# A change to a kernel

A Trainium2 kernel in Tile. Each change is traced through the code before it is run; then its result is given, and at the end why.

## The inputs

The reference program's inputs, by name, type and shape:

~~~text
x: float32 [6250, 256]
src: int32 [100000]
dst: int32 [100000]
L0_gnn_W1: float32 [6, 256, 256]
L0_gnn_b1: float32 [6, 256]
L0_gnn_g1: float32 [6, 256]
L0_gnn_be1: float32 [6, 256]
L0_gnn_W2: float32 [6, 256, 256]
L0_gnn_b2: float32 [6, 256]
L0_gnn_g2: float32 [6, 256]
L0_gnn_be2: float32 [6, 256]
L0_mix_kln_weight: float32 [8, 1, 32]
L0_mix_kln_bias: float32 [8, 1, 32]
L0_mix_vln_weight: float32 [8, 1, 32]
L0_mix_vln_bias: float32 [8, 1, 32]
L0_ffn_Wr: float32 [256, 8]
L0_ffn_br: float32 [8]
L0_ffn_W1: float32 [8, 256, 256]
L0_ffn_b1: float32 [8, 256]
L0_ffn_g1: float32 [8, 256]
L0_ffn_be1: float32 [8, 256]
L0_ffn_m1: float32 [8, 256]
L0_ffn_v1: float32 [8, 256]
L0_ffn_W2: float32 [8, 256, 256]
L0_ffn_b2: float32 [8, 256]
L0_ffn_g2: float32 [8, 256]
L0_ffn_be2: float32 [8, 256]
L0_ffn_m2: float32 [8, 256]
L0_ffn_v2: float32 [8, 256]
L0_ffn_Wo: float32 [8, 256, 256]
L0_ffn_bo: float32 [8, 256]
~~~

## The kernel

This version passes the check below. Parts that the changes do not touch are left out, as marked.

~~~python
from contextlib import ExitStack
import concourse.bass as bass
import concourse.tile as tile
from concourse import mybir
from concourse.masks import make_identity
from concourse._compat import with_exitstack
F32 = mybir.dt.float32
F32R = mybir.dt.float32r
F16 = mybir.dt.float16
I32 = mybir.dt.int32
AF = mybir.ActivationFunctionType
ALU = mybir.AluOpType
# ... lines 13 to 15 left out
P = 128
N = 6250
NB = 49
NP = NB * P
LAST = N - (NB - 1) * P
D = 256
DH = 2
E = 100000
HEADS = 8
HC = D // HEADS
# ... lines 26 to 29 left out
CW = 512
NC = (N + CW - 1) // CW
MW = CW // P
# ... lines 33 to 40 left out
ND = 7
SPLIT = ND * CW
HG = CW // 2
DB = 4
QB = 4
NDB = SPLIT // DB
# ... lines 47 to 55 left out
PER = (CW - WIN) // STEP + 1
SPLIT_1 = SPLIT - HG
T_OF = {split: split // STEP - STEP for split in (SPLIT, SPLIT_1)}
# ... lines 59 to 61 left out
CH = 7
NCH = NB // CH
# ... lines 64 to 67 left out
def weave(*lists):
    lists = [x if isinstance(x, tuple) else (0.0, 1.0, x) for x in lists]
    at = sorted(
        (a + (b - a) * (i + 0.5) / len(x), n, i)
        for n, (a, b, x) in enumerate(lists) for i in range(len(x))
    )
    for _, n, i in at:
        lists[n][2][i]()
# ... lines 76 to 84 left out
):
    nc = tc.nc
    pin = tc.keep_in_program_order
    NL = gW1.shape[0]
    NE = fW1.shape[0]
# ... lines 90 to 101 left out
    gv = const.tile([P, 6, NL * DH], F32, name="gv")
# ... lines 103 to 109 left out
    most = const.tile([P, DH, NL], F32, name="most")
    uf = const.tile([P, NL * DH], F32, name="uf")
# ... lines 112 to 151 left out
    def statistics(pool, n, src_of, mv):
        st = pool.tile([P, CH, 6], F32, name="ln_st")
        for j in range(n):
            nc.vector.bn_stats(st[:, j, :], src_of(j))
            nc.vector.bn_aggr(mv[:, j, :], st[:, j, :])
# ... lines 157 to 161 left out
    def products(to, terms):
        todo = [(a[0], b[0]) for a, b in terms]
        todo += [(a[1], b[0]) for a, b in terms]
        todo += [(a[0], b[1]) for a, b in terms]
        for i, (a, b) in enumerate(todo):
            yield a, b, i == 0, i == len(todo) - 1
# ... lines 168 to 199 left out
    def nodes_of(c):
        return min(CW, N - c * CW)
# ... lines 202 to 215 left out
    class Entry:
# ... lines 217 to 219 left out
        def fetch(self, c):
            m = min(MW, NB - c * MW)
            self.xcs[c] = self.pool.tile([P, MW, D], F32, name="xc", bufs=self.ahead)
            by_block(nc.sync, x, c * MW, m, self.xcs[c])
        def split(self, c, eng):
            xc = self.xcs.pop(c)
            pool = self.pool
            m = min(MW, NB - c * MW)
            w = m * P
            mvs = lnv[:, c * MW : c * MW + m, :]
            statistics(pool, m, lambda j: xc[:, j, :], mvs)
            xn = pool.tile([P, MW, D], F32, name="xn", bufs=2)
            shift = pool.tile([P, MW], F32, name="ln_shift", bufs=2)
# ... lines 233 to 240 left out
            xt = pool.tile([P, DH, CW], F32, name="xt", bufs=2)
            xs = pool.tile([P, 2, DH, CW], F32R, name="xs", bufs=2)
            for h in range(DH):
                pt = self.bank("pt", [P, MW, P])
                for j in range(m):
                    nc.tensor.transpose(pt[:, j, :], xn[:, j, h * P : (h + 1) * P], ident)
                nc.scalar.copy(xt[:, h, :w], pt[:, :m, :].rearrange("p a b -> p (a b)"))
            nc.vector.tensor_copy(xs[:, 0, :, :w], xt[:, :, :w])
            low(eng, xs[:, 1, :, :w], xt[:, :, :w], xs[:, 0, :, :w])
            nc.sync.dma_start(xnT_d[:, :, c * CW : c * CW + w], xt[:, :, :w])
            self.parts[c] = xs
        def rows(self, c):
            m = min(MW, NB - c * MW)
            y = self.y_of(c, m)
            to_rows(
                w1, nodes_of(c), self.parts.pop(c), lambda: self.bank("pr", [P, 2, D]),
                lambda j0, m: y[:, j0 : j0 + m, :],
            )
            by_row(y_d, c * CW, nodes_of(c), y, nc.sync)
    with ExitStack() as first:
        cp = first.enter_context(tc.tile_pool(name="pre1", bufs=1))
        wk = first.enter_context(tc.tile_pool(name="pre2", bufs=2))
# ... lines 263 to 269 left out
        def edges_in(t, a, o, fill):
            nc.vector.memset(t[96:P, :], fill)
# ... lines 272 to 279 left out
        entry = Entry(
            wk, lambda name, shape: bank(name, shape, name, 2 if name == "pr" else 3),
            lambda c, m: wk.tile([P, MW, 2 * D], F16, name="yt"), EARLY,
# ... lines 283 to 289 left out
        def rows_of_parameters(arrays, v):
# ... lines 291 to 293 left out
            for i, a in enumerate(arrays):
# ... lines 295 to 306 left out
        def derived():
# ... lines 308 to 313 left out
            mb = wk.tile([P, 2, (NL - 1) * DH], F32, name="mb", bufs=1)
            for i in range(2):
                nc.scalar.activation(mb[:, i, :], gv[:, 4 + i, : (NL - 1) * DH], AF.Abs)
# ... lines 317 to 353 left out
            before = cp.tile([P, NG], F32, name="before")
# ... lines 355 to 483 left out
    def expert_parts(tile_of):
        def step(e, i, a):
            raw = tile_of([P, DH, D], F32, "eraw")
            nc.sync.dma_start(raw, a[e].rearrange("(k p) o -> p k o", p=P))
            parts = tile_of([P, 2, DH, D], F32R, "eparts")
            pin(nc.scalar.copy(parts[:, 0], raw))
            pin(low(nc.vector, parts[:, 1], raw, parts[:, 0]))
            nc.sync.dma_start(wf_d[e, i], parts.bitcast(F32))
        return [
            lambda e=e, i=i, a=a: step(e, i, a)
            for e in range(NE) for i, a in enumerate((fW1, fW2, fWo))
        ]
    def load_experts(pool):
        wf = pool.tile([P, NE, 3, 2, DH, D], F32R, name="wf")
        def load(e):
            for i in range(3):
                nc.sync.dma_start(wf[:, e, i].bitcast(F32), wf_d[e, i])
        return wf, [lambda e=e: load(e) for e in range(NE)]
    def experts(ctx, wf, rows_into):
# ... lines 503 to 527 left out
        def enter(c):
# ... lines 529 to 537 left out
            xf = wk.tile([P, DH, CW], F32, name="xf")
            xp = wk.tile([P, 2, DH, CW], F32R, name="xp")
# ... lines 540 to 569 left out
        def biases(c):
            m = sizes[c]
            acc, _, gate = held[c]
# ... lines 573 to 593 left out
        def stage(i, e, m, of, sc, sh, name):
            n = m * P
            to = wk.tile([P, 2, DH, CW], F32R, name=name, bufs=2 if i == 0 else 1)
            for o in range(DH):
                ph = ps.tile([P, CW], F32, name="ph", tag="ph", bufs=4)
# ... lines 599 to 606 left out
                r = wk.tile([P, CW], F32, name="fr", bufs=3)
                nc.scalar.activation(
                    r[:, :n], ph[:, :n], AF.Relu, bias=sh[:, col : col + 1], scale=sc[:, col : col + 1]
# ... lines 610 to 615 left out
        def second(c, e):
            held[c, e] = stage(1, e, sizes[c], held[c, e], s2, t2, "h2")
        def third(c, e):
            acc, _, gate = held[c]
            h2 = held.pop((c, e))
# ... lines 621 to 623 left out
                py = ps.tile([P, 2, D], F32, name="py", tag="py", bufs=2)
# ... lines 625 to 640 left out
        todo = [(c, e) for c in range(len(sizes)) for e in range(NE)]
        enter(0)
        first(*todo[0])
        first(*todo[1])
        for i, (c, e) in enumerate(todo):
# ... lines 646 to 649 left out
            second(c, e)
            if i + 2 < len(todo):
                first(*todo[i + 2])
# ... lines 653 to 656 left out
    def fast():
        a_d = dram.tile([ND, P, NB, CW], F16, name="a_d")
        zT_d = dram.tile([P, DH, NP], F32, name="zT_d")
        baseT_d = dram.tile([P, DH, NP], F32, name="baseT_d")
        with ExitStack() as outer:
# ... lines 662 to 664 left out
            wp = right.enter_context(tc.tile_pool(name="gw", bufs=1, side="right"))
            sm = right.enter_context(tc.tile_pool(name="gs", bufs=1, side="right"))
# ... lines 667 to 680 left out
            def some(shape, dtype, name):
                return mk.tile(shape, dtype, name=name, tag="some")
            iota_i = some([P, KEYS], I32, "iota_i")
# ... lines 684 to 688 left out
            class Short:
                def __init__(self):
                    a = some([P, 2, DH, D], F32, "wtmp")
                    b = some([P, 4, D], F32, "xtmp")
# ... lines 693 to 696 left out
                def tile(self, shape, dtype, name):
                    return self.parts[name]
            def first_weights(l):
                scaled_weights(l, w1, Short(), bank, nc.sync)
            def second_weights(l):
                w2 = wp.tile([P, 2, DH, D], F32R, name="w2")
                raw = some([P, DH, D], F32, "w2raw")
                nc.sync.dma_start(raw, gW2[l].rearrange("(k p) o -> p k o", p=P))
                pin(nc.scalar.copy(w2[:, 0], raw))
                pin(low(nc.vector, w2[:, 1], raw, w2[:, 0]))
                return w2
            def bn_affine(st, gamma, beta, l):
                mv = sm.tile([P, DH, 2], F32, name="bn_mv")
                for h in range(DH):
                    nc.vector.bn_aggr(mv[:, h, :], st[:, h, :, :].rearrange("p a b -> p (a b)"))
                cols = slice(l * DH, (l + 1) * DH)
                sc = sm.tile([P, DH], F32, name="bn_sc", bufs=2)
                sh = sm.tile([P, DH], F32, name="bn_sh", bufs=2)
                rstd_of(sc, mv[:, :, 1], eps_gnn)
                nc.vector.tensor_mul(sc, sc, gv[:, gamma, cols])
                nc.vector.tensor_mul(sh, sc, mv[:, :, 0])
                nc.vector.tensor_sub(sh, gv[:, beta, cols], sh)
                return sc, sh
# ... lines 720 to 727 left out
            def dense_steps(l, st, n0, w, i, blocks_of):
                acc = []
                def step(s):
                    if s == 0 and w == CW:
                        acc.extend(bank("acc", [P, w], "acc", 4) for _ in range(DH))
                    elif s == 0:
                        both = bank("acc2", [P, DH, HG])
                        acc.extend(both[:, h, :w] for h in range(DH))
                    a = blocks_of(s)
                    k = rows_in(s)
                    ends = (0, DH - 1) if w < CW else (None, None)
                    for h in range(DH):
                        for q in range(2):
                            c0 = q * D + h * P
                            nc.tensor.matmul(
                                acc[h], y[:k, s, c0 : c0 + P], a[:k, :],
                                start=s == 0 and q == 0 and ends[0] in (h, None),
                                stop=s == NB - 1 and q == 1 and ends[1] in (h, None),
                            )
                    if s == NB - 1:
                        for h in range(DH):
                            take(l, h, n0, n0 + w, acc[h])
                            nc.vector.bn_stats(st[:, h, i, :], zb[:, h, n0 : n0 + w])
                return [lambda s=s: step(s) for s in range(NB)]
# ... lines 752 to 755 left out
            def sparse_steps(l, st, i0, split):
                steps = []
                cuts = groups_of(split)
                first_of = [STEP * t - BEFORE for t in cuts]
                def group(j):
# ... lines 761 to 779 left out
                    def begin():
                        acc.extend(bank("sacc", [P, CW], "sacc", 2) for _ in range(DH))
                        o = head * P - c0
                        put(y[:, head, :], wide[:, 3 * P - o : 3 * P - o + CW], 0, P, start=True)
# ... lines 784 to 786 left out
                    def finish():
                        for h in range(DH):
# ... lines 789 to 795 left out
                            nc.vector.bn_stats(st[:, h, i0 + j, :], zb[:, h, own0:own1])
                    def step(t):
                        if t == tiles[0]:
                            begin()
                        g = gp.tile([P, 2 * D], F16, name="g")
                        nc.gpsimd.indirect_dma_start(
                            out=g, out_offset=None, in_=y_d,
                            in_offset=bass.IndirectOffsetOnAxis(
                                ap=srcT[:, t - TB : t - TB + 1], axis=0
                            ),
                        )
                        hot = op.tile([P, WIN], F16, name="hot", bufs=16)
                        nc.vector.tensor_scalar(
                            hot, iota, dloc[:, t - TB : t - TB + 1], None, ALU.is_equal
                        )
                        put(g, hot, STEP * t - BEFORE - c0, P, stop=t == tiles[-1])
                        if t == tiles[-1]:
                            finish()
                    return [lambda t=t: step(t) for t in tiles]
                for j in range(len(cuts) - 1):
                    steps += group(j)
                return steps
            def build_steps(n0, w, tile_of, pb_of):
                a = []
                def step(b):
                    if b == 0:
                        a.append(tile_of())
                    c = n0 // DB + QB * b
                    both = some([P, P + KEYS, QB], F16, "both")
                    lo, ky = both[:, :P, :], both[:, P:, :]
                    nc.vector.tensor_tensor(
                        lo, iota4[:, :P, :], loT[:, None, c : c + QB].to_broadcast([P, P, QB]),
                        ALU.is_equal,
                    )
                    nc.vector.tensor_tensor(
                        ky, iota4, keyT[:, None, c : c + QB].to_broadcast([P, KEYS, QB]),
                        ALU.is_equal,
                    )
                    for u0 in range(0, QB, 2):
                        pb = pb_of("pb", [P, 2, KEYS])
                        for u in range(2):
                            nc.tensor.matmul(
                                pb[:, u, :], lo[:, :, u0 + u], ky[:, :, u0 + u], start=True, stop=True
                            )
                        c0 = (QB * b + u0) * DB
                        nc.scalar.copy(
                            a[0][:, :, c0 : c0 + 2 * DB].rearrange("p s (u d) -> p s u d", u=2),
                            pb.rearrange("p u (d s) -> p s u d", d=DB),
                        )
                    if b == w // (QB * DB) - 1:
                        v = min(w, P)
                        for m in range(n0, n0 + w, v):
                            part = a[0][:, m // P, m - n0 : m - n0 + v]
                            nc.vector.tensor_tensor(
                                part, part, eye[:, m % P : m % P + v], ALU.add
                            )
                return a, [lambda b=b: step(b) for b in range(w // (QB * DB))]
            def keep_steps(n0, w, tile_of, pieces=7):
                g0 = n0 % CW
                m = NB // pieces
                def step(i):
                    pin(nc.scalar.dma_start(
                        a_d[n0 // CW][:, i * m : i * m + m, g0 : g0 + w],
                        tile_of()[:, i * m : i * m + m, :],
                    ))
                return [lambda i=i: step(i) for i in range(pieces)]
            def split_chunk(r_pool, s_pool, n, of, l, sc, sh, n0):
                r = r_pool.tile([P, DH, CW], F32, name="r", tag="r", bufs=2)
                rs = s_pool.tile([P, 2, DH, CW], F32R, name="rs", tag="rs", bufs=3)
                with ExitStack() as urgent:
                    if n0 == 0:
                        urgent.enter_context(tc.high_priority())
                    for h in range(DH):
                        nc.scalar.activation(
                            r[:, h, :n], of[:, h, n0 : n0 + n], AF.Relu,
                            bias=sh[:, h : h + 1], scale=sc[:, h : h + 1],
                        )
                        if n0 == 0:
                            nc.vector.tensor_copy(rs[:, 0, h, :n], r[:, h, :n])
                    if n0 == 0:
                        for h in range(DH):
                            low(nc.vector, rs[:, 1, h, :n], r[:, h, :n], rs[:, 0, h, :n])
                if n0:
                    nc.vector.tensor_copy(rs[:, 0, :, :n], r[:, :, :n])
                    eng = nc.vector if n0 // CW % 4 == 1 else nc.gpsimd
                    low(eng, rs[:, 1, :, :n], r[:, :, :n], rs[:, 0, :, :n])
                return rs
            def second(l, w2, sc, sh, pool, out_of=None):
                st = sm.tile([P, DH, NC, 6], F32, name="st2")
                for c in range(NC):
                    n0, n = c * CW, nodes_of(c)
                    rs = split_chunk(pool, pool, n, zb, l, sc, sh, n0)
                    to = out_of() if out_of else zb[:, :, n0 : n0 + n]
                    for o in range(DH):
                        pz = bank("pz", [P, CW], "acc", 4)
                        by_matrix(pz[:, :n], [
                            (
                                [w2[:, q, h, o * P : (o + 1) * P] for q in range(2)],
                                [rs[:, q, h, :n] for q in range(2)],
                            )
                            for h in range(DH)
                        ])
                        col = l * DH + o
                        nc.scalar.activation(
                            to[:, o, :n], pz[:, :n], AF.Identity, bias=gv[:, 3, col : col + 1]
                        )
                        nc.vector.bn_stats(st[:, o, c, :], to[:, o, :n])
                    if out_of:
# ... lines 904 to 910 stand in the diff
                by_block(nc.scalar, x, c * MW, m, xm)
                for j in range(m):
                    pin(normalized(nc.vector, xm[:, j, :], xm[:, j, :], lnv[:, c * MW :, :], j))
                xh = xm[:, :m, :].rearrange("p t (h d) -> p (t h) d", d=HC)
                mean = sm.tile([P, MW * HEADS], F32, name="mean")
                nc.vector.tensor_reduce(mean[:, :nh], xh, AX.X, ALU.add)
                nc.vector.tensor_scalar_mul(mean[:, :nh], mean[:, :nh], 1.0 / HC)
# ... lines 918 to 925 stand in the diff
                nc.vector.tensor_scalar_add(mean[:, :nh], mean[:, :nh], MIX_EPS)
                nc.vector.reciprocal(mean[:, :nh], mean[:, :nh])
                nc.vector.memset(u[:, :, P : P + 1], 1.0)
                for h in range(P // HC):
                    heads = slice(h, None, P // HC)
                    nc.vector.tensor_tensor(
                        u[:, : m * DH, h * HC : (h + 1) * HC],
                        xh[:, heads, :],
                        mean[:, :nh][:, heads, None].to_broadcast([P, m * DH, HC]), ALU.mult,
                    )
                return u
            def mix_sums(c, u):
                m = min(MW, NB - c * MW)
                pm = bank("pm", [P, DH, MR + 1])
                for h in range(DH):
                    for j in range(m):
                        b = u[:, j * DH + h, :]
                        pin(nc.tensor.matmul(
                            pm[:, h, :MR], b[:, :P], b[:, :MR], start=j == 0, stop=j == m - 1
                        ))
                if c:
                    nc.vector.tensor_add(total, total, pm[:, :, :MR])
                else:
                    nc.vector.tensor_copy(total, pm[:, :, :MR])
            def mix_matrix():
                affine = some([P, 2, D], F32, "affine")
                for i, a in enumerate((vw, vb)):
                    nc.scalar.dma_start(
                        affine[:, i, :], a.rearrange("h o d -> (h o d)")[None, :].to_broadcast([P, D])
                    )
                two = some([P, 2, P], F32, "two")
                same, dg = two[:, 0, :], two[:, 1, :]
                nc.vector.memset(same, 0.0)
                for i in range(P // HC):
                    nc.vector.memset(same[i * HC : (i + 1) * HC, i * HC : (i + 1) * HC], 1.0)
                for h in range(DH):
                    cols = slice(h * P, (h + 1) * P)
                    sd = total[:, h, P : P + 1]
                    kw_h, kb_h = mixv[:, 0, h : h + 1], mixv[:, 1, h : h + 1]
                    nc.vector.tensor_scalar(dg, ident, sd, None, ALU.mult)
                    se = bank("se", [P, P])
                    nc.tensor.matmul(se, ones, dg, start=True, stop=True)
                    w = kvi[:, h, :]
                    nc.vector.tensor_scalar(w, total[:, h, :P], kw_h, None, ALU.mult)
                    nc.vector.scalar_tensor_tensor(w, se, kb_h, w, ALU.mult, ALU.add)
                    nc.vector.tensor_mul(w, w, affine[:, 0, cols])
                    cd = sm.tile([P, 2], F32, name="cd")
                    nc.vector.tensor_scalar(cd[:, 0:1], kb_h, float(N), None, ALU.mult)
                    nc.vector.scalar_tensor_tensor(
                        cd[:, 1:2], sd, kw_h, cd[:, 0:1], ALU.mult, ALU.add
                    )
                    nc.vector.scalar_tensor_tensor(
                        w, affine[:, 1, cols], cd[:, 1:2], w, ALU.mult, ALU.add
# ... lines 979 to 987 stand in the diff
                n0, n = c * CW, nodes_of(c)
                at = some([P, DH, CW], F32, "at")
                for h in range(DH):
                    pa = bank("pa", [P, CW])
                    pin(nc.tensor.matmul(
                        pa[:, :n], kvi[:, h, :], xt[:, h, :n], start=True, stop=True
                    ))
# ... lines 995 to 1026 stand in the diff
                n0 = 0
                ab = built()
                a, steps = build_steps(0, parts[0], lambda: ab[:, :, : parts[0]], bank)
                with tc.tile_pool(name="entry", bufs=1, side="right", reuse_waits="tile") as ep:
                    entry = Entry(
                        ep, lambda name, shape: bank(name, shape, "acc", 4),
                        lambda c, m: y[:, c * MW : c * MW + m, :], 3,
                    )
                    def enter(c):
                        if c < NC:
                            entry.split(c, nc.gpsimd)
                            if c + 3 < NC:
                                entry.fetch(c + 3)
                        if c > EARLY:
                            entry.rows(c - 1)
                    for c in range(EARLY, EARLY + 3):
                        entry.fetch(c)
                    weave(steps, [lambda c=c: enter(c) for c in range(EARLY, NC + 1)])
                zb = right.enter_context(
                    tc.tile_pool(name="z", bufs=1, side="right", reuse_waits="tile")
                ).tile([P, DH, NP], F32, name="zb")
                for i, w in enumerate(parts):
                    lists = [dense_steps(0, st, n0, w, i, lambda s, a=a: a[0][:, s, :])]
                    now = a
                    if i + 1 < len(parts):
                        v = parts[i + 1]
                        a, steps = build_steps(
                            n0 + w, v, (lambda: built()) if i else (lambda: ab[:, :, parts[0] :]),
                            lambda name, shape: bank(name, shape, "acc", 4),
                        )
                        lists.append((0.0, 0.9, steps))
                    if i == 1:
                        lists.append((0.0, 0.6, keep_steps(0, HG, lambda: ab)))
                    elif i:
                        lists.append((0.0, 0.6, keep_steps(n0, w, lambda t=now: t[0])))
                    m = round(len(sparse) * w / (SPLIT_1 - n0))
# ... lines 1063 to 1072 stand in the diff
            todo = expert_parts(some)
            for l in range(NL):
                if l:
                    st = sm.tile([P, DH, ND + len(groups_of(SPLIT)) - 1, 6], F32, name="st")
                    dense = []
                    for g in range(ND):
                        held = {}
                        def blocks_of(s, g=g, held=held):
                            if s % CH == 0:
                                held[0] = big.tile([P, CH, CW], F16, name="a", tag="big")
# ... lines 1083 to 1092 stand in the diff
                        for n0 in range(SPLIT_1, SPLIT, w):
                            a, steps = build_steps(
                                n0, w,
                                lambda: big.tile([P, NB, w], F16, name="abuf2", tag="big"),
                                bank,
# ... lines 1098 to 1116 stand in the diff
                    n0, n = c * CW, nodes_of(c)
                    rs = split_chunk(big, big, n, zb, l, sc, sh, n0)
                    s = n0 // P
                    to_rows(
                        w1, n, rs, lambda: bank("pr", [P, 2, D], "acc", 4),
                        lambda j0, m: y[:, s + j0 : s + j0 + m, :],
                    )
                    by_row(y_d, n0, n, y[:, s : s + (n + P - 1) // P, :], nc.sync)
            inner.close()
            wf, loads = load_experts(outer.enter_context(tc.tile_pool(name="fw", bufs=1)))
            with tc.tile_pool(name="end", bufs=2, reuse_waits="tile") as pool:
                def out_of():
# ... lines 1129 to 1135 stand in the diff
            sh5 = const.tile([P, DH], F32, name="sh5")
            sc, sh = bn_affine(st2, 4, 5, NL - 1)
            nc.vector.tensor_copy(sc5, sc)
            nc.vector.tensor_copy(sh5, sh)
            psums.close()
            right.close()
            def rows_into(wk, ps, c, b0, m, acc):
                n0, n = b0 * P, min(m * P, N - b0 * P)
                zt = wk.tile([P, DH, CW], F32, name="zt", bufs=1)
                nc.scalar.dma_start(zt[:, :, :n], zT_d[:, :, n0 : n0 + n])
                bt = wk.tile([P, DH, CW], F32, name="bt", bufs=1)
                nc.scalar.dma_start(bt[:, :, :n], baseT_d[:, :, n0 : n0 + n])
                by_block(nc.scalar, x, b0, m, acc)
                for h in range(DH):
                    nc.scalar.activation(
                        zt[:, h, :n], zt[:, h, :n], AF.Identity,
                        bias=sh5[:, h : h + 1], scale=sc5[:, h : h + 1],
                    )
                    nc.vector.tensor_add(zt[:, h, :n], zt[:, h, :n], bt[:, h, :n])
                for j0 in range(0, m, 2):
                    v = min(2, m - j0)
                    k = min(P, n - j0 * P)
                    px = ps.tile([P, 2, D], F32, name="px", tag="mx", bufs=2)
                    for u in range(v):
                        a = (j0 + u) * P
                        for h in range(DH):
                            nc.tensor.transpose(
                                px[:k, u, h * P : (h + 1) * P], zt[:, h, a : a + k], ident
                            )
                    nc.vector.tensor_add(
                        acc[:k, j0 : j0 + v, :], acc[:k, j0 : j0 + v, :], px[:k, :v, :]
                    )
            experts(outer, wf, rows_into)
    def general():
        x2_d = dram.tile([N, D], F32, name="x2_d")
        with ExitStack() as third:
            nodes = third.enter_context(tc.tile_pool(name="nodes", bufs=1))
            adj = dram.tile([NP, NP], F32, name="adj")
            base = dram.tile([NP, D], F32, name="base")
            hN = nodes.tile([P, NB, D], F32, name="hN")
            hT = nodes.tile([P, DH, NP], F32, name="hT")
            def to_features(psum, tag, c, src_of):
                for h in range(DH):
                    for j0, j1 in ((0, 4), (4, CH)):
                        pt = psum.tile([P, 4, P], F32, name="pt", tag=tag)
                        for j in range(j0, j1):
                            nc.tensor.transpose(pt[:, j - j0, :], src_of(j)[:, h * P : (h + 1) * P], ident)
                        n0 = c * CHW + j0 * P
                        to = hT[:, h, n0 : n0 + (j1 - j0) * P]
# ... lines 1185 to 1189 left out
            with ExitStack() as first:
                cp = first.enter_context(tc.tile_pool(name="first1", bufs=1))
                wk = first.enter_context(tc.tile_pool(name="first2", bufs=2))
# ... lines 1193 to 1199 left out
                for t, a, fill in ((sv, src, N + 1), (dv, dst, 0)):
                    nc.vector.memset(t, fill)
# ... lines 1202 to 1225 left out
                nc.gpsimd.affine_select(
                    out=weigh[:, Q - 1, :], in_=weigh[:, Q - 1, :], compare_op=ALU.is_gt, fill=1.0,
# ... lines 1228 to 1234 left out
                def scatter(g):
# ... lines 1236 to 1254 left out
                    for q in range(Q):
# ... lines 1256 to 1265 left out
                        for o in sent if g < EC // Q - 1 else []:
                            tc.declare_no_dep(d.ins, o.ins, reason="no place is in both")
                        sent.append(d)
                    before[:] = sent
                affine = cp.tile([P, 4, D], F32, name="affine")
                for i, a in enumerate((kw, kb, vw, vb)):
# ... lines 1272 to 1276 left out
                for i in range(P // HC):
                    nc.vector.memset(heads[i * HC : (i + 1) * HC, i * HC : (i + 1) * HC], 1.0)
# ... lines 1279 to 1290 left out
                def keys_values(c):
                    nh = CH * HEADS
                    xn = hN[:, c * CH : (c + 1) * CH, :].rearrange("p t (h d) -> p (t h) d", d=HC)
                    mean = wk.tile([P, nh], F32, name="mx_mean")
                    nc.vector.tensor_reduce(mean, xn, AX.X, ALU.add)
                    nc.vector.tensor_scalar_mul(mean, mean, 1.0 / HC)
                    kt = wk.tile([P, CH, D], F32, name="kt")
                    vt = wk.tile([P, CH, D], F32, name="vt")
                    kh = kt.rearrange("p t (h d) -> p (t h) d", d=HC)
                    vh = vt.rearrange("p t (h d) -> p (t h) d", d=HC)
                    nc.vector.tensor_tensor(
                        kh, xn, mean[:, :, None].to_broadcast([P, nh, HC]), ALU.subtract
# ... lines 1303 to 1306 left out
                    nc.scalar.activation(ss, ss, AF.Sqrt, scale=1.0 / (HC - 1))
                    nc.vector.tensor_scalar_add(ss, ss, MIX_EPS)
                    nc.vector.reciprocal(ss, ss)
                    nc.vector.tensor_mul(kh, kh, ss[:, :, None].to_broadcast([P, nh, HC]))
# ... lines 1311 to 1325 left out
                def attend(c):
                    xc = wk.tile([P, CH, D], F32, name="xc")
                    if c == NCH - 1:
                        nc.vector.memset(xc[96:P, CH - 1, :], 0.0)
                    rows_of(x, c, CH, xc)
                    for j in range(CH):
                        s = c * CH + j
                        po = psum.tile([P, D], F32, name="po", tag="pt")
                        for h in range(DH):
                            nc.tensor.matmul(
                                po[:, h * P : (h + 1) * P], hT[:, h, s * P : (s + 1) * P], kv[:, h, :],
                                start=True, stop=True,
                            )
                        nc.vector.tensor_add(xc[:, j, :], xc[:, j, :], hN[:, s, :])
                        nc.vector.tensor_add(xc[:, j, :], xc[:, j, :], po)
                    nc.sync.dma_start(
                        base[c * CHW : (c + 1) * CHW, :].rearrange("(t p) d -> p t d", p=P), xc
                    )
                rest = [lambda c=c: normalize(c) for c in range(NCH)]
                rest += [lambda c=c: keys_values(c) for c in range(NCH)]
# ... lines 1346 to 1350 left out
                rest.append(between)
                rest += [lambda c=c: attend(c) for c in range(NCH)]
                every = EC // Q // (len(rest) + 1)
                for g in range(EC // Q):
                    scatter(g)
                    if g % every == every - 1 and rest:
                        rest.pop(0)()
                for f in rest:
                    f()
            zp = third.enter_context(tc.tile_pool(name="zp", bufs=1))
            with ExitStack() as second:
                ap_ = second.enter_context(tc.tile_pool(name="adj_in", bufs=4))
                wp = second.enter_context(tc.tile_pool(name="gnn_w", bufs=2))
                wk = second.enter_context(tc.tile_pool(name="gnn_wk", bufs=2))
                acc_ps = second.enter_context(tc.tile_pool(name="gnn_acc", bufs=5, space=PSUM))
                psum = second.enter_context(tc.tile_pool(name="gnn_ps", bufs=3, space=PSUM))
                def valid(i):
                    return min(HW, N - i * HW)
                def bn_affine(st, gamma, beta, l):
                    mv = wk.tile([P, DH, 2], F32, name="bn_mv")
                    for h in range(DH):
                        nc.vector.bn_aggr(mv[:, h, :], st[:, h, :, :].rearrange("p a b -> p (a b)"))
                    cols = slice(l * DH, (l + 1) * DH)
                    sc = wk.tile([P, DH], F32, name="bn_sc")
                    sh = wk.tile([P, DH], F32, name="bn_sh")
                    rstd_of(sc, mv[:, :, 1], eps_gnn)
                    nc.vector.tensor_mul(sc, sc, gv[:, gamma, cols])
                    nc.vector.tensor_mul(sh, sc, mv[:, :, 0])
                    nc.vector.tensor_sub(sh, gv[:, beta, cols], sh)
                    return sc, sh
                for l in range(NL):
                    w1 = wp.tile([P, DH, D], F32, name="w1")
                    w2 = wp.tile([P, DH, D], F32, name="w2")
                    nc.scalar.dma_start(w1, gW1[l].rearrange("(k p) o -> p k o", p=P))
                    nc.scalar.dma_start(w2, gW2[l].rearrange("(k p) o -> p k o", p=P))
                    z = zp.tile([P, DH, NP], F32, name="z", tag="z")
                    st = wk.tile([P, DH, 2 * NCH, 6], F32, name="bn_st")
                    for g in range(NCH):
                        acc = [
                            [acc_ps.tile([P, HW], F32, name="acc") for _ in range(2)] for _ in range(DH)
# ... lines 1391 to 1403 left out
                        for i in range(2):
# ... lines 1405 to 1409 left out
                            for o in range(DH):
# ... lines 1411 to 1421 left out
                                nc.vector.bn_stats(st[:, o, b, :], z[:, o, n0 : n0 + valid(b)])
                    sc, sh = bn_affine(st, 1, 2, l)
                    st = wk.tile([P, DH, 2 * NCH, 6], F32, name="bn_st")
                    for b in range(2 * NCH):
                        n0 = b * HW
                        r = wk.tile([P, DH, HW], F32, name="relu")
                        for h in range(DH):
                            nc.scalar.activation(
                                r[:, h, :], z[:, h, n0 : n0 + HW], AF.Relu,
                                bias=sh[:, h : h + 1], scale=sc[:, h : h + 1],
                            )
                        for o in range(DH):
                            pz = psum.tile([P, HW], F32, name="pz", tag="pz")
                            for h in range(DH):
                                nc.tensor.matmul(
                                    pz, w2[:, h, o * P : (o + 1) * P], r[:, h, :],
# ... lines 1438 to 1443 left out
                            nc.vector.bn_stats(st[:, o, b, :], hT[:, o, n0 : n0 + valid(b)])
                    sc, sh = bn_affine(st, 4, 5, l)
                    last = l == NL - 1
                    for g in range(NCH):
                        for h in range(DH):
                            part = hT[:, h, g * CHW : (g + 1) * CHW]
                            nc.scalar.activation(
                                part, part, AF.Identity if last else AF.Relu,
                                bias=sh[:, h : h + 1], scale=sc[:, h : h + 1],
# ... lines 1453 to 1494 left out
def kernel(**inputs):
# ... lines 1496 to 1502 left out
    for name in _INS:
        a = _np.ascontiguousarray(inputs[name])
        arrays[f"in_{name}_dram"] = a
        args.append(nc.dram_tensor(f"in_{name}_dram", a.shape, _mybir.dt.from_np(a.dtype), kind="ExternalInput").ap())
    for i, (shape, dtype) in enumerate(_OUTS):
        dt = _mybir.dt.from_np(_np.dtype(dtype))
        args.append(nc.dram_tensor(f"out_{i}_dram", shape, dt, kind="ExternalOutput").ap())
# ... lines 1510 to 1514 left out
~~~

## The check

Each version is built for the chip and then run in the instruction-level simulator with its race detector on. The run must end, and the outputs must be finite and agree with the reference within bounds. A version can fail by a data race, a semaphore race, a deadlock, NaN or inf, wrong values, a read of memory that it has not written, or a refusal by the build. The simulator fills memory that was never written with NaN and refuses most reads of bytes that still belong to an earlier tile. Tile gives a tile its slot at its first write; tiles of one tag take their slots in the order in which the code first writes them, while other ready work may be reordered; a deadlock over slots is found when the kernel is built.

## Change 1, to the kernel above

~~~diff
--- before.py
+++ after.py
@@ -904,7 +904,7 @@
                         nc.scalar.dma_start(zT_d[:, :, n0 : n0 + n], to[:, :, :n])
                 return st
             MR = P + 1
-            def mix_rows(c):
+            def mix_rows(c, place):
                 m = min(MW, NB - c * MW)
                 nh = m * HEADS
                 xm = some([P, MW, D], F32, "xm")
@@ -918,8 +918,8 @@
                 nc.vector.tensor_tensor(
                     xh, xh, mean[:, :nh, None].to_broadcast([P, nh, HC]), ALU.subtract
                 )
-                u = some([P, MW * DH, P + 4], F32, "u")
-                sq = u.rearrange("p a b -> p (a b)")[:, : m * D].rearrange("p (a b) -> p a b", b=HC)
+                u = place.rearrange("p (a b) -> p a b", b=P + 4)
+                sq = place[:, : m * D].rearrange("p (a b) -> p a b", b=HC)
                 nc.scalar.activation(sq, xh, AF.Square)
                 nc.vector.tensor_reduce(mean[:, :nh], sq, AX.X, ALU.add)
                 nc.scalar.activation(mean[:, :nh], mean[:, :nh], AF.Sqrt, scale=1.0 / (HC - 1))
@@ -979,9 +979,9 @@
                     )
                     nc.vector.scalar_tensor_tensor(w, w, 1.0 / N, same, ALU.mult, ALU.mult)
                     nc.vector.tensor_add(w, w, ident)
-            def attend_load(c):
+            def attend_load(c, place):
                 n0, n = c * CW, nodes_of(c)
-                xt = some([P, DH, CW], F32, "xt")
+                xt = place[:, : DH * CW].rearrange("p (a b) -> p a b", b=CW)
                 nc.scalar.dma_start(xt[:, :, :n], xnT_d[:, :, n0 : n0 + n])
                 return xt
             def attend(c, xt):
@@ -995,32 +995,35 @@
                     nc.scalar.copy(at[:, h, :n], pa[:, :n])
                 nc.scalar.dma_start(baseT_d[:, :, n0 : n0 + n], at[:, :, :n])
             sums, atts = list(range(NC)), list(range(NC))
-            def prepare(k):
-                if sums:
-                    cs = [sums.pop(0) for _ in range(min(k, len(sums)))]
-                    us = [mix_rows(c) for c in cs]
-                    def work():
-                        for c, u in zip(cs, us):
-                            mix_sums(c, u)
-                        if not sums:
-                            mix_matrix()
-                else:
-                    cs = [atts.pop(0) for _ in range(min(k, len(atts)))]
-                    xts = [attend_load(c) for c in cs]
-                    def work():
-                        for c, xt in zip(cs, xts):
-                            attend(c, xt)
-                return work
+            LU = MW * DH * (P + 4)
+            def filler(k, place_of):
+                ready = []
+                def step(todo, load, work, i):
+                    if todo:
+                        c = todo.pop(0)
+                        ready.append((work, c, load(c, place_of(i))))
+                def steps(i):
+                    if sums:
+                        step(sums, mix_rows, mix_sums, i)
+                    else:
+                        step(atts, attend_load, attend, i)
+                def work():
+                    for f, c, u in ready:
+                        f(c, u)
+                return [lambda i=i: steps(i) for i in range(k)], work
+            def of_some(i):
+                return some([P, LU], F32, "fill")
             nc.scalar.dma_start(
                 y[:, : EARLY * MW, :],
                 y_d[: EARLY * CW, :].rearrange("(t p) d -> p t d", p=P),
             )
-            w2 = second_weights(0)
             parts = [P, P] + [HG] * ((SPLIT_1 - HG) // HG)
             n_sparse = len(groups_of(SPLIT_1)) - 1
             st = sm.tile([P, DH, len(parts) + n_sparse, 6], F32, name="st0")
             sparse = sparse_steps(0, st, len(parts), SPLIT_1)
-            work = []
+            fill1, work1 = filler(1, of_some)
+            fill2, work2 = filler(1, of_some)
+            w2s = []
             with tc.tile_pool(name="built", bufs=2) as bp:
                 def built():
                     return bp.tile([P, NB, HG], F16, name="abuf")
@@ -1063,10 +1066,13 @@
                     lists.append(sparse[:m])
                     del sparse[:m]
                     if i == len(parts) - 1:
-                        lists.append((0.5, 1.0, [lambda: work.append(prepare(3))]))
+                        lists.append([
+                            lambda: w2s.append(second_weights(0)), lambda: first_weights(1),
+                            *fill1, *fill2,
+                        ])
                     weave(*lists)
                     n0 += w
-            work.pop()()
+            work1()
             with tc.high_priority():
                 sc, sh = bn_affine(st, 1, 2, 0)
             big = inner.enter_context(tc.tile_pool(name="big", bufs=3))
@@ -1083,10 +1089,23 @@
                                 nc.sync.dma_start(held[0], a_d[g][:, s : s + CH, :])
                             return held[0][:, s % CH, :]
                         dense += dense_steps(l, st, g * CW, CW, g, blocks_of)
-                    w2s = []
                     other = [lambda: w2s.append(second_weights(l))]
+                    if l + 1 < NL:
+                        other.append(lambda: first_weights(l + 1))
                     other += todo[:6]
                     del todo[:6]
+                    if l >= NL - 2:
+                        if l == NL - 2:
+                            other.append(mix_matrix)
+                        plain = filler(3 + l % 2, of_some)
+                        other += [f for g in plain[0] for f in (g, plain[1])]
+                    wide_of = []
+                    def of_rs(i):
+                        if i == 0:
+                            wide_of.append(big.tile([P, 2, LU], F32, name="fills", tag="rs"))
+                        return wide_of[0][:, i, :]
+                    fill1, work1 = filler(2, of_rs)
+                    fill2, work2 = filler(2, of_some) if l + 1 < NL else ([], None)
                     rest = []
                     if l == 1:
                         w = HG // 4
@@ -1098,19 +1117,16 @@
                             )
                             rest += steps + keep_steps(n0, w, lambda a=a: a[0], 1)
                     weave(
-                        dense, (0.02, 1.0, sparse_steps(l, st, ND, SPLIT)), (0.1, 0.6, other),
-                        (0.0, 0.7, rest), (0.7, 0.9, [lambda: work.append(prepare(3))]),
-                    )
-                    w2 = w2s[0]
-                    work.pop()()
+                        dense, (0.02, 1.0, sparse_steps(l, st, ND, SPLIT)), (0.1, 0.9, other + fill1 + fill2),
+                        (0.0, 0.7, rest),
+                    )
+                    work1()
                     with tc.high_priority():
                         sc, sh = bn_affine(st, 1, 2, l)
                 if l == NL - 1:
                     break
-                work.append(prepare(2))
-                st2 = second(l, w2, sc, sh, big)
-                first_weights(l + 1)
-                work.pop()()
+                st2 = second(l, w2s.pop(), sc, sh, big)
+                work2()
                 with tc.high_priority():
                     sc, sh = bn_affine(st2, 4, 5, l)
                 for c in range(NC):
@@ -1129,7 +1145,7 @@
                     if loads:
                         loads.pop(0)()
                     return pool.tile([P, DH, CW], F32, name="zo")
-                st2 = second(NL - 1, w2, sc, sh, pool, out_of)
+                st2 = second(NL - 1, w2s.pop(), sc, sh, pool, out_of)
             for f in loads:
                 f()
             sc5 = const.tile([P, DH], F32, name="sc5")
~~~

### Trace

1. The diff, hunk by hunk.
- `mix_rows(c, place)`: `u` and `sq` become views of a passed buffer instead of a new `some` tile.
- `attend_load(c, place)`: `xt` becomes a view of the buffer.
- `prepare` becomes `filler(k, place_of)`, with `LU`, `of_some` and lists `ready`. The call of `mix_matrix()` when `sums` runs empty is gone.
- Layer 0: `second_weights(0)` and `first_weights(1)` move into the last weave, with `fill1` and `fill2` of one item each; `work1()` follows.
- Layers l >= 1: `first_weights(l + 1)` moves into `other`. For `l >= NL - 2` there is a `plain` filler, and at `l == NL - 2` a `mix_matrix`. `of_rs` takes a tile of tag `rs` in `big`. `fill1` and `fill2` have two items each.
- The weave spans change; `work1()` and `work2()` replace `work.pop()()`; `w2s.pop()` replaces `w2`.

2. Shapes of the views. `LU = MW * DH * (P + 4)` = 4·2·132 = 1056. `place.rearrange("p (a b) -> p a b", b=P + 4)` gives [128, 8, 132], the old shape of `u`. `sq` takes m·256, at most 1024 elements. `xt` takes `DH * CW` = 1024. All fit in 1056. `sq` is reduced into `mean` before the memset and the multiply rewrite the bytes as `u`, as in the old order. Closed by the unchanged lines between.

3. Tag `rs`. The new tile is [P, 2, 1056] F32, 8448 bytes, against [P, 2, 2, 512] F32R, 8192 bytes. `tc.tile_pool(name="big", bufs=3)` gives three slots, the same as `bufs=3` in `split_chunk`. Growth is 768 bytes in all, too small to sum. The tile is held from the weave to `work1()`, which is traced before `second` asks for its `rs` tiles. `of_rs(1)` is called only after `of_rs(0)` when items remain, so `wide_of[0]` exists. No hold crosses a request for `rs` that it could block.

4. Weights. Does `first_weights(1)` in layer 0 overwrite `w1` too early? Layer 0 uses it in `entry.rows`, traced in the weave before the loop over `parts`; the next reader is `to_rows(w1, ...)` at the end of layer 0. For l >= 1, `first_weights(l + 1)` comes after layer l−1's `to_rows`. Tile orders the write after the older reads. `w2s` gets one entry per layer, and each is popped once: by `second(l, w2s.pop(), ...)`, or after the break by `second(NL - 1, w2s.pop(), ...)`. Closed.

5. How large is NL? `NC = (6250 + 511) // 512` = 13, so `sums` and `atts` hold 13 each. In the passing code the calls take 3 and 2 per layer, and 3 in the last. Sums: 3, 2, 3, 2, 3 = 13, ending in the weave of layer 2. Attends: 2 in layer 2, then 5 per layer, then 3. With NL = 5 that is 2 + 5 + 3 = 10, leaving `baseT_d` chunks unwritten that `rows_into` reads. With NL = 6 it is 2 + 5 + 5 + 3 = 15, enough. The passing code therefore needs NL >= 6.

6. The new count, with NL = 6. The pops happen when the steps of `other + fill1 + fill2` run, in list order.
- l = 0: `fill1` takes sum 0, `fill2` takes sum 1.
- l = 1: 2, 3 and 4, 5.
- l = 2: 6, 7 and 8, 9.
- l = 3: `fill1` takes 10, 11; the first step of `fill2` takes 12.

The last step of `fill2` at l = 3 finds `sums` empty. Does it stay idle? The code is `if sums: ... else: step(atts, attend_load, attend, i)`. `atts` is still full, so it pops 0 and appends `(attend, 0, xt)` to that filler's `ready`.

7. When does that attend run? At l = 3, `work2()` comes after `second(l, ...)`: `for f, c, u in ready: f(c, u)` calls `mix_sums(12, u)`, then `attend(0, xt)`. The latter issues `nc.tensor.matmul(pa[:, :n], kvi[:, h, :], xt[:, h, :n], ...)`.

Who writes `kvi` before it? The printed writer is `mix_matrix`: `w = kvi[:, h, :]`, then `tensor_scalar(w, total[:, h, :P], kw_h, ...)`. Its only call is now `if l == NL - 2: other.append(mix_matrix)`, in layer 4's weave. The removed `if not sums: mix_matrix()` used to place it before any attend. So the read in layer 3 precedes the first write in program order. Tile derives dependencies from traced order and cannot move a later write ahead of an earlier read.

8. Does a larger NL escape? With NL = 7, layers 0 to 4 offer 2 + 4·4 = 18 items, 13 of them sums. The attends again begin at l = 3, while `mix_matrix` moves to l = 5, so it is worse. The allocation of `kvi` is left out; no printed line fills it earlier, and the passing code needed no such fill.

9. Is chunk 0 repaired later? `atts.pop(0)` removed 0, so attend(0) is not called again. Its result goes by `at` to `baseT_d[:, :, n0 : n0 + n]`, which `rows_into` adds into the output. Bad bytes would reach the output.

10. Remaining: `ready` is never cleared, and `plain` runs `plain[1]` after each load. At l = 4 the three items are attended 1, 2, then 3 at a time. Is that wrong? `attend` only rewrites the same `baseT_d` region with the same values, so repetition is harmless; `mix_sums` would be counted twice, but no sums are left by l = 4.

The repetition does keep the `some` tiles live: at l = 5 four `fill` tiles are alive at the fourth `work`, which also asks for `at`. In traced order the old path had four such tiles live at once (u0, u1, xm2, u2). The slot count of `mk` is left out. Even with four, the last two matmuls of the first item do not depend on `at` and could free its tile given enough PSUM banks. A deadlock is possible but not shown.

11. Partial order of sums: `total` is copied at c = 0 in layer 0's `work1()`, and added to for c = 1 in `work2()`, then in increasing order. Correct.

12. Weighing. The read of `kvi` in layer 3, before any write, holds for every NL that the passing code admits and on every schedule. NaN in chunk 0 of `baseT_d` would be the consequence if the simulator only supplied its fill, but the offence itself is a read of a tile not yet written, whose bytes may also still be an earlier tile's. A slot deadlock ranks below it, since it depends on a count that is not printed. The forecast is a failure by reading unwritten memory.

Verdict before the run: it reads memory that it has not written, or goes out of bounds (chance of passing: 4 in 100).

### Result

The version read memory that it had not written, or went out of bounds.

~~~text
RuntimeError: Attempt to read data for sbuf tensor kvi_622 (id: 83) accessed memory that's uninitialized
~~~

## Trying a fix

Steps 6 and 7 found it: `kvi_622` is the `kvi` that layer 3's `attend(0, xt)` reads. `filler` must choose its kind when made, before `sums` empties, so the spare step idles. Step 10's repeated `work` is mended too, since it prolongs the life of `fill` tiles.

~~~diff
--- before.py
+++ after.py
@@ -999,4 +999,5 @@
             def filler(k, place_of):
                 ready = []
+                summing = bool(sums)
                 def step(todo, load, work, i):
                     if todo:
@@ -1004,10 +1005,11 @@
                         ready.append((work, c, load(c, place_of(i))))
                 def steps(i):
-                    if sums:
+                    if summing:
                         step(sums, mix_rows, mix_sums, i)
                     else:
                         step(atts, attend_load, attend, i)
                 def work():
-                    for f, c, u in ready:
+                    while ready:
+                        f, c, u = ready.pop(0)
                         f(c, u)
                 return [lambda i=i: steps(i) for i in range(k)], work
~~~

With NL = 6, which is likely, the sum fillers offer 2 + 4·3 = 14 steps for 13 sums, and the spare one idles. `mix_matrix` then precedes every attend. Layers 4 and 5 offer 3 + 2 + 2 and 4 + 2 attends, exactly 13. Emptying `ready` shortens the tiles' lives. A slot deadlock or a space total in the left-out pools remains the main risk; the exact count makes passing likely. Chance of passing: 88 in 100.

The patched version passed the check.

The run confirms the whole patch in the simulator; it was not run on a chip. It cures the fault by keeping layer 3's spare step from starting an attend, and gives up only that early attend. The `while ready:` hunk was not tested alone. `mix_matrix` stays tied to `l == NL - 2`: with NL = 7 the attends would begin in layer 4 and it in layer 5, so that line would need mending.

## Why change 1 failed

The rule is in the check: a version fails by a read of memory that it has not written, so most reads of a tile, the matmul's read of `kvi` here among them, need a write traced before them. Before the change, each `prepare` call picked one list, and its `work` ran `mix_matrix()` as soon as `sums` was empty, ahead of any attend.

The fault is real for a chip too: the attend would use leftover bytes, and wrong values for chunk 0 would reach the output.

The trace in hindsight. Steps 6 and 7 decided it, and they hold. Step 1 is wrong in one detail: `fill2` does not have two items in every layer from 1 on, since it is `([], None)` in the last. The forecast did not rest on that. Recounted: 14 offers for 13 sums at NL = 6, 18 offered in layers 0 to 4 at NL = 7, 8448 against 8192 bytes for tag `rs`, 768 in all.

Steps 7 and 8 rested on the left-out allocation of `kvi`; the message settles that nothing had filled the bytes read. The pass bears out NL = 6: with 7 or more, the patched version would still attend before `mix_matrix`.

Step 10's slot deadlock rested on the left-out count of `mk`. The read error likely came from a simulated run, so the build had found no deadlock. The patched version meets none either, but it also drops the repeated attends, so its pass says nothing of them.

To carry over. When work items are spread over filler slots and the step between two phases moves to a fixed layer, count slots against items layer by layer, and check that a spare slot cannot start the second phase before that step is traced.
